# A change to a kernel

A Trainium2 kernel in Tile. Each change is traced through the code before it is run; then its result is given, and at the end why.

## The inputs

The reference program's inputs, by name, type and shape:

~~~text
x: float32 [8, 512, 256]
ctx_1024: float32 [8, 64, 256]
mask_BxSxS2_ik1: int32 [8, 512, 64]
L0_attn_W_q: float32 [256, 256]
L0_attn_W_k: float32 [256, 256]
L0_attn_W_v: float32 [256, 256]
L0_attn_W_o: float32 [256, 256]
L0_attn_W_down_kv: float32 [256, 64]
L0_attn_W_up_k: float32 [64, 256]
L0_attn_W_up_v: float32 [64, 256]
L0_ffn_W_exp: float32 [256, 1024]
L0_ffn_b_exp: float32 [1024]
L0_ffn_up_weights: float32 [10, 512, 2, 2]
L0_ffn_up_bias: float32 [1024]
L0_ffn_down_weights: float32 [10, 512, 2, 2]
L0_ffn_W_con: float32 [1024, 256]
L0_ffn_b_con: float32 [256]
L0_ffn_down_bias: float32 [256]
L1_attn_wq: float32 [1024, 256]
L1_attn_w_kv_down: float32 [128, 256]
L1_attn_w_k_up: float32 [1024, 128]
L1_attn_w_v_up: float32 [1024, 128]
L1_attn_wo: float32 [256, 1024]
L1_xattn_Wq1: float32 [256, 512]
L1_xattn_Wk1: float32 [256, 512]
L1_xattn_Wv1: float32 [256, 512]
L1_xattn_Wk2: float32 [256, 512]
L1_xattn_Wv2: float32 [256, 512]
L1_xattn_Wo: float32 [512, 256]
L1_xattn_bo: float32 [256]
L1_ffn_gamma: float32 [256]
L1_ffn_beta: float32 [256]
L1_ffn_router_w: float32 [8, 256]
L1_ffn_W1: float32 [8, 256, 1024]
L1_ffn_W2: float32 [8, 1024, 256]
~~~

## The kernel

This version passes the check below. Parts that the changes do not touch are left out, as marked.

~~~python
from contextlib import ExitStack, contextmanager
from functools import partial
import numpy as np
import concourse.bass as bass
import concourse.tile as tile
from concourse import mybir
from concourse._compat import with_exitstack
from concourse.masks import make_identity
F32 = mybir.dt.float32
I32 = mybir.dt.int32
AF = mybir.ActivationFunctionType
ALU = mybir.AluOpType
AX = mybir.AxisListType
PSUM = bass.MemoryType.PSUM
P = 128
S = 512
D = 256
S2 = 64
NT = S // P
KC = D // P
NEG = -1.0e30
LN_EPS = 1e-5
SLOT = 2048
BLK = 256
def _pipeline(units, stages, later=None):
    units = list(units)
    for step in range(len(units) + len(stages) - 1):
        for k, stage in enumerate(stages):
            if 0 <= step - k < len(units):
                stage(*units[step - k])
        if later:
            later.pop(0)()
    while later:
        later.pop(0)()
@with_exitstack
def decoder_kernel(ctx: ExitStack, tc: tile.TileContext, a: dict, out: bass.AP):
    nc = tc.nc
    NB = a["x"].shape[0]
    NE = a["mo_w1"].shape[0]
    REGION = NB * S
    NBLK = 2 * REGION // BLK + NE - 1
    ROW = D + NE + 1
    pe, act, dve, pool, sp = nc.tensor, nc.scalar, nc.vector, nc.gpsimd, nc.sync
    const = ctx.enter_context(tc.tile_pool(name="const", bufs=1))
    ring = ctx.enter_context(tc.tile_pool(name="ring", bufs=8))
    work = ctx.enter_context(tc.tile_pool(name="work", bufs=2))
    pp = {}
    @contextmanager
    def psum(name, s, t, o):
        with (
            tc.tile_pool(name=f"ps_s{name}", bufs=s, space=PSUM) as pp["s"],
            tc.tile_pool(name=f"ps_t{name}", bufs=t, space=PSUM) as pp["t"],
            tc.tile_pool(name=f"ps_o{name}", bufs=o, space=PSUM) as pp["o"],
        ):
            yield
    def phase(name):
        return tc.tile_pool(name=name, bufs=2, side="right", reuse_waits="tile")
    def slot(name):
        return ring.tile([P, SLOT], F32, tag="slot", name=name)
    def s_tile(name):
        return pp["s"].tile([P, 2, 512], F32, tag="s", name=name)
    def t_tile(name):
        return pp["t"].tile([P, 4, P], F32, tag="t", name=name)
    def o_tile(name):
        return pp["o"].tile([P, 512], F32, tag="o", name=name)
    n_evac = [0]
    def evac(dst, src):
        n_evac[0] += 1
        if n_evac[0] % 2:
            dve.tensor_copy(dst, src)
        else:
            act.copy(dst, src)
    ident = const.tile([P, P], F32, name="ident")
    make_identity(nc, ident)
    mhalf = const.tile([P, NT], F32, name="mhalf")
    pool.memset(mhalf, -0.5)
    one = const.tile([1, 1], F32, name="one")
    pool.memset(one, 1.0)
    row16 = const.tile([P, 4], F32, name="row16")
    pool.memset(row16, 0.0)
    pool.affine_select(
        out=row16, in_=row16, compare_op=ALU.not_equal, fill=1.0, base=-16, pattern=[[-32, 4]], channel_multiplier=1
    )
    aug = const.tile([P, 1], F32, name="aug")
    dve.tensor_reduce(aug, row16, AX.X, ALU.add)
    noaug = const.tile([P, 1], F32, name="noaug")
    dve.tensor_scalar(noaug, aug, -1.0, 1.0, ALU.mult, ALU.add)
    xs = [const.tile([P, NT, D], F32, name=f"x{b}") for b in range(NB)]
    def load_x(b):
        sp.dma_start(out=xs[b], in_=a["x"][b].rearrange("(i p) d -> p i d", p=P))
    load_x(0)
    def rows(w):
        return w.rearrange("(c p) n -> p c n", p=P)
    w0 = slot("w0")
    wkT = w0[:, 0:512].rearrange("p (c n) -> p c n", c=KC)
    wvT = w0[:, 512:1024].rearrange("p (c n) -> p c n", c=KC)
# ... lines 97 to 99 left out
    wupv = w0[0:64, 1792:2048]
    w1 = slot("w1")
    wq0 = w1[:, 0:1024].rearrange("p (c n) -> p c n", c=KC)
    fall, rise = w1[:, 1024:1536], w1[:, 1536:2048]
    wo0 = const.tile([P, KC, D], F32, name="wo0")
    decay = slot("decay").rearrange("p (i n) -> p i n", i=NT)
    sp.dma_start(out=wkT, in_=rows(a["l0_wkT"]))
    sp.dma_start(out=wvT, in_=rows(a["l0_wvT"]))
    sp.dma_start(out=wdown, in_=rows(a["l0_wdown"]))
    sp.dma_start(out=wq0, in_=rows(a["l0_wq"]))
    sp.dma_start(out=wupk, in_=a["l0_wupk"])
    sp.dma_start(out=wupv, in_=a["l0_wupv"])
    sp.dma_start(out=fall, in_=a["decay"][0].partition_broadcast(P))
    sp.dma_start(out=rise, in_=a["decay"][S - 1].partition_broadcast(P))
    dve.tensor_scalar(rise, rise, float(np.exp(0.01 * (S - 1))), None, ALU.mult)
    for t in (fall, rise):
        dve.tensor_scalar(t, t, noaug, aug, ALU.mult, ALU.add)
    sp.dma_start(out=decay, in_=a["decay"].rearrange("(i p) n -> p i n", p=P))
    sp.dma_start(out=wo0, in_=rows(a["l0_wo"]))
    for b in range(1, NB):
        load_x(b)
    wup = slot("wup").rearrange("p (c n) -> p c n", c=KC)
    wdnT = slot("wdnT").rearrange("p (c n) -> p c n", c=KC)
    sp.dma_start(out=wup, in_=rows(a["ff_wexp"]))
    sp.dma_start(out=wdnT, in_=rows(a["ff_wconT"]))
    upb = const.tile([P, 8], F32, name="upb")
    sp.dma_start(out=upb, in_=a["ff_upb"].rearrange("(c p) -> p c", p=P))
    dnb = const.tile([P, D], F32, name="dnb")
    dnb2 = work.tile([P, D], F32, tag="r", name="dnb2", bufs=1)
    sp.dma_start(out=dnb, in_=a["ff_bcon"].partition_broadcast(P))
    sp.dma_start(out=dnb2, in_=a["ff_dbias"].partition_broadcast(P))
    pool.tensor_tensor(dnb, dnb, dnb2, ALU.add)
    bo1 = const.tile([P, D], F32, name="bo1")
    sp.dma_start(out=bo1, in_=a["xa_bo"].partition_broadcast(P))
    ctxT = const.tile([P, KC, NB * S2], F32, name="ctxT")
    sp.dma_start(out=ctxT, in_=rows(a["ctxT"]))
    small = const.tile([P, 16], F32, name="small")
    sp.dma_start(out=small, in_=a["small"])
    hmask, rev = small[:, 0:8], small[:, 8:16]
    def transposed(dst, src, width=D):
        for c in range(width // P):
            t = t_tile("tT")
            for i in range(NT):
                pe.transpose(t[:, i, :], src[:, i, c * P : (c + 1) * P], ident)
            evac(dst[:, c, :], t.rearrange("p i n -> p (i n)"))
    def x_transposed(b):
        xT = work.tile([P, KC, S], F32, tag="xT", name="xT")
        transposed(xT, xs[b])
        return xT
    def normed(dst, r, on_act=False):
        st = work.tile([P, NT, 6], F32, tag="st", name="st")
        mv = work.tile([P, NT, 2], F32, tag="mv", name="mv")
        ve = work.tile([P, NT], F32, tag="ve", name="ve")
        rs = work.tile([P, NT], F32, tag="rs", name="rs")
        for i in range(NT):
            dve.bn_stats(st[:, i, :], r[:, i, :])
            dve.bn_aggr(mv[:, i, :], st[:, i, :])
        dve.tensor_scalar(ve, mv[:, :, 1], LN_EPS, None, ALU.add)
        pool.tensor_tensor(rs, ve, mhalf, ALU.pow)
        if on_act:
            dve.scalar_tensor_tensor(ve, mv[:, :, 0], -1.0, rs, ALU.mult, ALU.mult)
        for i in range(NT):
            if on_act:
                act.activation(dst[:, i, :], r[:, i, :], AF.Identity, bias=ve[:, i : i + 1], scale=rs[:, i : i + 1])
                continue
            dve.tensor_scalar(
                dst[:, i, :], r[:, i, :], mv[:, i, 0:1], rs[:, i : i + 1], ALU.subtract, ALU.mult
            )
    def r_tile():
        return work.tile([P, NT, D], F32, tag="r", name="r", bufs=1)
    def project_and_norm(b, lhs, w, n, plus, later=None):
        r = r_tile()
        def piece(i2):
            o = o_tile("o_out").rearrange("p (i n) -> p i n", i=2)
            for j in range(2):
                i = 2 * i2 + j
                for c in range(n):
                    pe.matmul(
                        o[:, j, :],
                        lhsT=lhs[:, c, i * P : (i + 1) * P],
                        rhs=w[:, c, :],
                        start=(c == 0),
                        stop=(c == n - 1),
                    )
            dve.tensor_tensor(r[:, 2 * i2 : 2 * i2 + 2, :], o, plus[:, 2 * i2 : 2 * i2 + 2, :], ALU.add)
            if i2 == NT // 2 - 1:
                normed(xs[b], r)
        for i2 in range(NT // 2):
            if later is None:
                piece(i2)
            else:
                later.append(partial(piece, i2))
    def p_tile(n=S, bufs=3):
        return ph.tile([P, 2, n], F32, tag="p", name="p", bufs=bufs)
    def pt_tile():
        return ph.tile([P, 2, NT, P], F32, tag="pt", name="pt")
    def col(name, n):
        return work.tile([P, n], F32, tag=name, name=name, bufs=4)
    def masked_softmax(s, p, m, n, scale, add_or_mult, sums, at):
        mx = col("mx", 2)
        nm = col("nm", 2)
        op, reduced = add_or_mult
        for j in range(2):
            dve.tensor_tensor_reduce(
                out=p[:, j, 0:n],
                in0=s[:, j, 0:n],
                in1=m,
                scale=1.0,
                scalar=-3.0e38,
                op0=op,
                op1=reduced,
                accum_out=mx[:, j : j + 1],
            )
        dve.tensor_scalar(nm, mx, -scale, None, ALU.mult)
        for j in range(2):
            act.activation(
                p[:, j, 0:n], p[:, j, 0:n], AF.Exp,
                bias=nm[:, j : j + 1], scale=scale, accum_out=sums[:, at + j : at + j + 1],
            )
    def probs_transposed(p, pt, n):
        for j in range(2):
            t = t_tile("tP")
            for k in range(n):
                pe.transpose(t[:, k, :], p[:, j, k * P : (k + 1) * P], ident)
            evac(pt[:, j, 0:n, :], t[:, 0:n, :])
    def butterfly_ops(bfly, bias_row, ahead=4):
        def in_turn(*operands):
            tc.keep_in_program_order(pool.tensor_tensor(*operands))
        def coef(name, k, at, rows_):
            w = bfly.tile([P, 512], F32, tag="coef", name="coef", bufs=ahead + 1)
            sp.dma_start(out=w[0:rows_], in_=a[name][k, at].partition_broadcast(rows_))
            return w
        def stage(name, k, ys, cross):
            stride = 2**k
            nb = 512 // stride
            to_a, to_b = cross
            for y, rows_, n in ys:
                v = y.rearrange("p c (k two s) -> p c k two s", two=2, s=stride)
                va, vb = [[v[:, c, :, j, :] for c in range(n)] for j in range(2)]
                def temp(name):
                    t = bfly.tile([P, KC, 512], F32, tag=name, name=name, bufs=1)
                    return [t[0:rows_, c].rearrange("p (k s) -> p k s", s=stride) for c in range(n)]
                def scaled_by(dst, src, w, rows_=rows_):
                    in_turn(dst, src, w[0:rows_].rearrange("p (k s) -> p k s", s=stride), ALU.mult)
                t1, t2 = temp("bt1"), temp("bt2")
                for at, dst, src in ((to_a, t1, vb), (to_b, t2, va), (0, va, va), (3, vb, vb)):
                    for c in range(n):
                        yield partial(coef, name, k, at, rows_) if c == 0 else None, partial(scaled_by, dst[c], src[c]), True
                    if at in (0, 3):
                        for c in range(n):
                            yield None, partial(in_turn, src[c], src[c], (t1 if at == 0 else t2)[c], ALU.add), False
        def stages():
            row = bias_row.unsqueeze(1)
            for k in range(10):
                yield from stage("ff_upw", k, ((wup, P, KC), (row, 1, 1)), (1, 2))
            for k in reversed(range(10)):
                yield from stage("ff_dnw", k, ((wdnT, P, KC),), (2, 1))
        waiting, coefs, last = [], 0, None
        for fetch, run, mult in stages():
            waiting.append((fetch and fetch(), run, mult))
            coefs += fetch is not None
            while coefs == ahead:
                w, run, mult = waiting.pop(0)
                if w is not None:
                    last, coefs = w, coefs - 1
                run(*([last] if mult else []))
                yield
        for w, run, mult in waiting:
            last = w if w is not None else last
            run(*([last] if mult else []))
            yield
    live = {}
    def qk_tiles():
        q = ph.tile([P, S], F32, tag="q", name="q")
        k = ph.tile([P, S], F32, tag="k", name="k")
        return q, k
    def l0_prepare(b):
        def turn(c):
            if c == 0:
                live["xT", b] = work.tile([P, KC, S], F32, tag="xT", name="xT")
            t = t_tile("tT")
            for i in range(NT):
                pe.transpose(t[:, i, :], xs[b][:, i, c * P : (c + 1) * P], ident)
            act.copy(live["xT", b][:, c, :], t.rearrange("p i n -> p (i n)"))
        def latent():
            xT = live["xT", b]
            latT = work.tile([P, S], F32, tag="lat", name="lat")
            o = t_tile("o_lat").rearrange("p i n -> p (i n)")
            for k in range(KC):
                pe.matmul(o[0:64, :], lhsT=wlat[:, k, :], rhs=xT[:, k, :], start=(k == 0), stop=(k == KC - 1))
            act.copy(latT[0:64, :], o[0:64, :])
            live["lat", b] = latT
        def values():
            latT = live["lat", b]
            v = vaug[b % 2]
            s = s_tile("s_v")
            for t in range(NT):
                pe.matmul(
                    s[:, t // 2, (t % 2) * D : (t % 2 + 1) * D],
                    lhsT=latT[0:64, t * P : (t + 1) * P],
                    rhs=wupv,
                    start=True,
                    stop=True,
                )
            act.copy(
                v[:, :, 0:272].rearrange("p i (h n) -> p i h n", n=17)[:, :, :, 0:16],
                s.rearrange("p j (i h n) -> p (j i) h n", i=2, n=16),
            )
            live["att", b] = work.tile([P, NT, D], F32, tag="att", name="att")
        return [partial(turn, 0), partial(turn, 1), latent, values]
    def l0_project(b, g):
        xT, latT = live["xT", b], live["lat", b]
        q, k = qk_tiles()
        s = s_tile("s_qk")
        for c in range(KC):
            pe.matmul(s[:, 0, :], lhsT=wq0[:, c, g * P : (g + 1) * P], rhs=xT[:, c, :], start=(c == 0), stop=(c == KC - 1))
        pe.matmul(s[:, 1, :], lhsT=wupk[:, g * P : (g + 1) * P], rhs=latT[0:64, :], start=True, stop=True)
        act.copy(q, s[:, 0, :])
        act.activation(k, s[:, 1, :], AF.Identity, bias=aug)
        live["qk", b, g] = q, k
        live["mx", b, g] = col("mx", 16).rearrange("p (i j) -> p i j", i=NT)
        live["diag", b, g] = diags[g % 2]
    def l0_maxima(b, g, i):
        q, k = live["qk", b, g]
        mx = live["mx", b, g]
        for pair in range(2):
            s = s_tile("s_sc")
            for j in range(2):
                h = 32 * (2 * pair + j)
                pe.matmul(
                    s[:, j, :], lhsT=q[h : h + 32, i * P : (i + 1) * P], rhs=k[h : h + 32, :], start=True, stop=True
                )
            for j in range(2):
# ... lines 333 to 349 left out
    def l0_shift(b, g):
# ... lines 351 to 360 left out
        for name, x, tab in (("kr", k, rise), ("kf", k, fall), ("qf", q, fall), ("qr", q, rise)):
            t = ph.tile([P, S], F32, tag=name, name=name)
# ... lines 363 to 365 left out
    def l0_probs(b, g, kt):
# ... lines 367 to 380 left out
        for s in s2:
            pt = ph.tile([P, 2, S], F32, tag="pt", name="pt", bufs=3)
# ... lines 383 to 385 left out
    def l0_values(b, g, kt):
        pts = live.pop(("pt", b, g, kt))
        if kt == 0:
            live["o", b, g] = o_tile("o_pv")
        v, o = vaug[b % 2], live["o", b, g]
        for h in range(4):
            n = (4 * g + h) * 17
            pe.matmul(
                o[32 * h : 32 * h + 32, :],
                lhsT=v[:, kt, n : n + 32],
                rhs=pts[h // 2][:, h % 2, :],
                start=(kt == 0),
                stop=(kt == NT - 1),
            )
        if kt == NT - 1:
            oT = ph.tile([P, S], F32, tag="oT", name="oT", bufs=1)
            act.copy(oT, live.pop(("o", b, g)))
            live["oT", b, g] = oT
            del live["st", b, g], live["diag", b, g]
    def l0_finish(b, g):
        oT, att = live.pop(("oT", b, g)), live["att", b]
        t = t_tile("tO")
        for i in range(NT):
            pe.transpose(t[:, i, :], oT[:, i * P : (i + 1) * P], ident)
        t = t.rearrange("p i (h n) -> p i h n", n=32)
        rsum = col("rsum", 16).rearrange("p (i h) -> p i h", i=NT)
        dve.reciprocal(rsum, t[:, :, :, 16])
        dve.tensor_tensor(
            att[:, :, g * 64 : (g + 1) * 64].rearrange("p i (h n) -> p i h n", h=4),
            t[:, :, :, 0:16],
            rsum.unsqueeze(3).to_broadcast([P, NT, 4, 16]),
            ALU.mult,
        )
    def l0_output(b):
        aT = ph.tile([P, KC, S], F32, tag="aT", name="aT", bufs=1)
        r = r_tile()
        def turn(c):
            t = t_tile("tT")
            for i in range(NT):
                pe.transpose(t[:, i, :], live["att", b][:, i, c * P : (c + 1) * P], ident)
            act.copy(aT[:, c, :], t.rearrange("p i n -> p (i n)"))
        def product(i2):
            o = t_tile("o_out").rearrange("p (j i) n -> p j (i n)", j=2)
            for j in range(2):
                i = 2 * i2 + j
                for c in range(KC):
                    pe.matmul(
                        o[:, j, :], lhsT=aT[:, c, i * P : (i + 1) * P], rhs=wo0[:, c, :], start=(c == 0), stop=(c == KC - 1)
                    )
            dve.tensor_tensor(r[:, 2 * i2 : 2 * i2 + 2, :], o, xs[b][:, 2 * i2 : 2 * i2 + 2, :], ALU.add)
            if i2 == 1:
                normed(xs[b], r, on_act=True)
        return [partial(turn, 0), partial(turn, 1), partial(product, 0), partial(product, 1)]
    with tc.tile_pool(name="bfly", bufs=1, side="right") as bfly, phase("l0_self") as ph, psum("a", 3, 1, 1):
        vaug = [ph.tile([P, NT, 288], F32, name=f"vaug{n}", bufs=1) for n in range(2)]
        mneg = ph.tile([P, NT, P], F32, name="mneg", bufs=1)
        pool.memset(mneg, 0.0)
        for n in range(2):
            pool.memset(vaug[n], 1.0)
        scored = slot("scored").rearrange("p (h n) -> p h n", h=4)
        diags = [slot(f"diag{i}").rearrange("p (i h n) -> p i h n", i=NT, h=4) for i in range(2)]
        dve.tensor_tensor(wkT, wkT, wvT, ALU.add)
        o = o_tile("o_wlat")
        for c in range(KC):
            for k in range(KC):
                pe.matmul(
                    o[:, c * 64 : (c + 1) * 64],
                    lhsT=wkT[:, k, c * P : (c + 1) * P],
                    rhs=wdown[:, k, :],
                    start=(k == 0),
                    stop=(k == KC - 1),
                )
        dve.tensor_copy(wlat.rearrange("p c n -> p (c n)"), o[:, 0 : KC * 64])
        bias_row = bfly.tile([1, 1024], F32, name="bias_row")
        sp.dma_start(out=bias_row, in_=a["ff_bexp"].rearrange("(o n) -> o n", o=1))
        butterfly = butterfly_ops(bfly, bias_row)
        units = [(b, g) for b in range(NB) for g in range(4)]
        later = []
        for piece in l0_prepare(0):
            piece()
        for u in units[:2]:
            l0_project(*u)
        for u in units[:2]:
            for i in range(NT):
                l0_maxima(*u, i)
            if u == units[0]:
                l0_shift(*u)
        l0_project(*units[2])
        for n, (b, g) in enumerate(units):
            ahead2 = units[n + 2] if n + 2 < len(units) else None
            if g == 0 and b + 1 < NB:
                later.extend(l0_prepare(b + 1))
            for kt in range(NT):
                l0_probs(b, g, kt)
                if kt:
                    l0_values(b, g, kt - 1)
                elif n:
                    l0_values(*units[n - 1], NT - 1)
                if ahead2:
                    l0_maxima(*ahead2, kt)
                if kt == 1 and n + 1 < len(units):
                    l0_shift(*units[n + 1])
                if kt == 2 and n:
                    l0_finish(*units[n - 1])
                    if g == 0:
                        later.extend(l0_output(b - 1))
                if later:
                    later.pop(0)()
                for _ in range(3 - kt % 2):
                    next(butterfly, None)
                if kt == NT - 1 and n + 3 < len(units):
                    l0_project(*units[n + 3])
        l0_values(*units[-1], NT - 1)
        l0_finish(*units[-1])
        later.extend(l0_output(NB - 1))
        for piece in later:
            piece()
        for _ in butterfly:
            pass
        o = o_tile("o_bias")
        for f in range(8):
            pe.matmul(o[:, f : f + 1], lhsT=bias_row[0:1, f * P : (f + 1) * P], rhs=one, start=True, stop=True)
        dve.tensor_tensor(upb, o[:, 0:8], upb, ALU.add)
    ctx.enter_context(psum("b", 2, 2, 2))
    wqT = slot("wqT").rearrange("p (c n) -> p c n", c=KC)
    turned = slot("turned").rearrange("p (two j n) -> p two j n", two=2, j=2)
    kd_ku = slot("kd_ku")
    wkdT = kd_ku[:, 0:256].rearrange("p (c n) -> p c n", c=KC)
    wkuT = kd_ku[:, 256:1280]
    wvuT = slot("vu")[:, 0:1024]
    woT1 = slot("woT1").rearrange("p (c n) -> p c n", c=8)
    tabs = slot("tabs")
    cs = tabs[:, 0:1024].rearrange("p (t n) -> p t n", t=2)
    causal = tabs[:, 1024:1536]
    sp.dma_start(out=wqT, in_=rows(a["at_wqT"]))
    sp.dma_start(out=wkdT, in_=rows(a["at_wkdT"]))
    sp.dma_start(out=wkuT, in_=a["at_wkuT"])
    sp.dma_start(out=wvuT, in_=a["at_wvuT"])
    sp.dma_start(out=cs[:, 0, :], in_=a["rope"][0])
    for h in range(0, P, 32):
        sp.dma_start(out=cs[h : h + 32, 1, :], in_=a["rope"][1][h ^ 32 : (h ^ 32) + 32, :])
    sp.dma_start(out=causal, in_=a["causal"])
    sp.dma_start(out=woT1, in_=rows(a["at_woT"]))
    def l0x_pre(b, i):
        if i:
            return
        xT = x_transposed(b)
        bd = work.tile([P, KC, 8, S2], F32, tag="att", name="bd")
        for c in range(KC):
            pool.tensor_tensor(
                bd[:, c],
                ctxT[:, c, b * S2 : (b + 1) * S2].unsqueeze(1).to_broadcast([P, 8, S2]),
                hmask.unsqueeze(2).to_broadcast([P, 8, S2]),
                ALU.mult,
            )
        mi = ph.tile([P, NT, S2], I32, tag="mi", name="mi")
        sp.dma_start(out=mi, in_=a["mask"][b].rearrange("(i p) k -> p i k", p=P))
        bias = ph.tile([P, NT, S2], F32, tag="bias", name="bias")
        dve.tensor_scalar(bias, mi, 1.0, 1.0e9, ALU.subtract, ALU.mult)
        v2 = ph.tile([P, 8, 32], F32, tag="v2", name="v2")
        pool.memset(v2, 0.0)
        for j in range(2):
            sp.dma_start(
                out=v2[64 * j : 64 * (j + 1), :, 16 * j : 16 * (j + 1)],
                in_=a["ctx"][b * S2 : (b + 1) * S2, :].rearrange("k (h two n) -> k h two n", two=2, n=16)[:, :, j, :],
            )
        live["xT", b], live["bd", b], live["bias", b], live["v2", b] = xT, bd, bias, v2
    def l0x_scores(b, i):
        xT, bd, bias = live["xT", b], live["bd", b], live["bias", b]
        s = s_tile("s_xs")
        for c in range(KC):
            pe.matmul(
                s[:, c, :],
                lhsT=xT[:, c, i * P : (i + 1) * P],
                rhs=bd[:, c].rearrange("p h k -> p (h k)"),
                start=True,
                stop=True,
            )
        p = p_tile().rearrange("p j n -> p (j n)")[:, 0:1024].rearrange("p (h k) -> p h k", h=16)
        mx, sums = col("mx16", 16), col("sums16", 16)
# ... lines 566 to 578 left out
    def l0x_transposes(b, i):
        p, sums = live.pop(("p", b, i))
        pf = p.rearrange("p h k -> p (h k)")
        pt = pt_tile().rearrange("p j k n -> p (j k) n")
        for c in range(2):
            t = t_tile("tP")
            for h in range(4):
                pe.transpose(t[:, h, :], pf[:, (4 * c + h) * P : (4 * c + h + 1) * P], ident)
            evac(pt[:, 4 * c : 4 * c + 4, :], t)
        live["pt", b, i] = pt, sums
    def l0x_values(b, i):
        pt, sums = live.pop(("pt", b, i))
        v2 = live["v2", b]
        o = o_tile("o_xpv")
        for h in range(8):
            pe.matmul(o[:, h * 32 : (h + 1) * 32], lhsT=pt[:, h, :], rhs=v2[:, h, :], start=True, stop=True)
        rsum = col("rsum16", 16)
        dve.reciprocal(rsum, sums)
# ... lines 597 to 599 left out
        dve.tensor_tensor(
            r[:, i, :].rearrange("p (h n) -> p h n", h=16),
            o[:, 0:D].rearrange("p (h n) -> p h n", h=16),
            rsum.unsqueeze(2).to_broadcast([P, 16, 16]),
            ALU.mult,
        )
        pool.tensor_tensor(r[:, i, :], r[:, i, :], xs[b][:, i, :], ALU.add)
        if i == NT - 1:
            normed(xs[b], r)
# ... lines 609 to 612 left out
    def big_tile(name, bufs=1):
        return ph.tile([P, 8, S], F32, tag="big", name=name, bufs=bufs)
    def ffn_up(b):
        xT = x_transposed(b)
        g = big_tile("g", 2)
        for f2 in range(4):
            s = s_tile("s_h")
            for j in range(2):
                f = 2 * f2 + j
                for c in range(KC):
                    pe.matmul(
                        s[:, j, :],
                        lhsT=wup[:, c, f * P : (f + 1) * P],
                        rhs=xT[:, c, :],
                        start=(c == 0),
                        stop=(c == KC - 1),
                    )
            for j in range(2):
                f = 2 * f2 + j
                act.activation(g[:, f, :], s[:, j, :], AF.Gelu, bias=upb[:, f : f + 1])
        xb = work.tile([P, NT, D], F32, tag="att", name="xb")
        pool.tensor_tensor(xb, xs[b], dnb.unsqueeze(1).to_broadcast([P, NT, D]), ALU.add)
        live["g", b] = g, xb
    def ffn_down(b):
        g, xb = live.pop(("g", b))
        project_and_norm(b, g, wdn, 8, xb)
    with phase("l0_ffn") as ph:
        wdn = ph.tile([P, 8, D], F32, tag="wdn", name="wdn", bufs=1)
        for f in range(0, 8, 2):
            t = t_tile("tW")
            for j in range(4):
                pe.transpose(t[:, j, :], wdnT[:, j % 2, (f + j // 2) * P : (f + j // 2 + 1) * P], ident)
            evac(wdn[:, f : f + 2, :].rearrange("p f n -> p (f n)"), t.rearrange("p j n -> p (j n)"))
        _pipeline([(b,) for b in range(NB)], [ffn_up, ffn_down])
    dram = ctx.enter_context(tc.tile_pool(name="dram", bufs=1, space=bass.MemoryType.DRAM))
    rows_in = dram.tile([NE * REGION, ROW], F32, name="rows_in")
    total = dram.tile([NB * S + P, D], F32, name="total")
    keep = ctx.enter_context(tc.tile_pool(name="routing", bufs=1))
    inumbers = keep.tile([P, NB * NT + NE], I32, name="inumbers")
    numbers = keep.tile([P, NB * NT + NE], F32, name="numbers")
    tokens_at = keep.tile([P, NB * NT + 1], F32, name="tokens_at")
    pool.iota(inumbers[:, 0 : NB * NT + 1], pattern=[[P, NB * NT + 1]], base=0, channel_multiplier=1)
    dve.tensor_copy(tokens_at, inumbers[:, 0 : NB * NT + 1])
    zero = keep.tile([P, ROW], F32, name="zero")
    pool.memset(zero, 0.0)
    dve.tensor_copy(zero[:, D + NE : D + NE + 1], tokens_at[:, NB * NT : NB * NT + 1])
    fills = rows_in.rearrange("(n r p) d -> n p r d", p=P, r=NT)
    for n in range(NE * REGION // (NT * P)):
        sp.dma_start(out=fills[n], in_=zero.unsqueeze(1).to_broadcast([P, NT, ROW]))
    def l1_prepare(b, c):
        cols = slice(c * P, (c + 1) * P)
        def share():
            xT = x_transposed(b)
            latT = work.tile([P, S], F32, tag="lat", name="lat")
            o = o_tile("o_lat")
            for k in range(KC):
                pe.matmul(o, lhsT=wkdT[:, k, :], rhs=xT[:, k, :], start=(k == 0), stop=(k == KC - 1))
            evac(latT, o)
            live["xT", b], live["lat", b] = xT, latT
        def q_and_k():
            xT, latT = live["xT", b], live["lat", b]
            s = s_tile("s_q")
            for kc in range(KC):
                pe.matmul(s[:, 0, :], lhsT=wqT[:, kc, cols], rhs=xT[:, kc, :], start=(kc == 0), stop=(kc == KC - 1))
            pe.matmul(s[:, 1, :], lhsT=wkuT[:, cols], rhs=latT, start=True, stop=True)
            qk = ph.tile([P, 2, S], F32, tag="qk", name="qk", bufs=2)
            other = turned[:, c % 2]
            dve.tensor_tensor(qk, s, cs[:, 0, :].unsqueeze(1).to_broadcast([P, 2, S]), ALU.mult)
            dve.tensor_tensor(other, s, cs[:, 1, :].unsqueeze(1).to_broadcast([P, 2, S]), ALU.mult)
            for h in range(0, P, 32):
                g = h ^ 32
                pool.dma_start(out=qk[h : h + 32], in_=other[g : g + 32], accum_op=ALU.add)
            live["qk", b, c] = qk
        def v():
            latT = live["lat", b]
            t = t_tile("t_v")
            for j in range(NT):
                pe.matmul(t[:, j, :], lhsT=latT[:, j * P : (j + 1) * P], rhs=wvuT[:, cols], start=True, stop=True)
            v = ph.tile([P, NT, P], F32, tag="vc", name="vc", bufs=3)
            act.copy(v, t)
            qk = live.pop(("qk", b, c))
            live["qkv", b, c] = qk[:, 0, :], qk[:, 1, :], v
        return ([share] if c == 0 else []) + [q_and_k, v]
    ahead = [piece for b in range(NB) for c in range(8) for piece in l1_prepare(b, c)]
    def l1_pre(b, c, i):
        if (b, c, i) == (0, 0, 0):
            for _ in range(3):
                ahead.pop(0)()
        due = {0: [], 1: [0], 2: [1], 3: []}[i] if c < 7 else {0: [0], 1: [1], 2: [2], 3: []}[i]
        for _ in due:
            if ahead:
                ahead.pop(0)()
    def scaled(p, sums, n):
        rsum = col("rsum", 4)
        dve.reciprocal(rsum[:, 0:2], sums[:, 0:2])
        for j in range(2):
            dve.tensor_scalar(p[:, j, 0:n], p[:, j, 0:n], rsum[:, j : j + 1], None, ALU.mult)
    put_off = []
    def nothing(*_):
        pass
    def l1_scores(b, c, i):
        q, k, _ = live["qkv", b, c]
# ... lines 715 to 722 left out
        sums = col("sums", 4)
# ... lines 724 to 726 left out
    def l1_transposes(b, c, i):
        pt = pt_tile()
        probs_transposed(live.pop(("p", b, c, i)), pt, i + 1)
        live["pt", b, c, i] = pt
    def out_tile(b, c, i):
        if i == 0:
            live["o", b, c] = o_tile("o_pv")
        return live["o", b, c][:, i * P : (i + 1) * P]
    def out_done(b, c, w, n, plus, then=None):
        if c == 0:
            live["aT", b] = big_tile("aT")
        aT = live["aT", b]
        evac(aT[:, c, :], live.pop(("o", b, c)))
        if c == n - 1:
            project_and_norm(b, aT, w, n, plus(), put_off)
            if then:
                then(b)
    def l1_values(b, c, i):
        pt = live.pop(("pt", b, c, i))
        _, _, v = live["qkv", b, c]
# ... lines 747 to 773 left out
    for dst, name in ((wk2, "xa_wk2"), (wv2, "xa_wv2"), (wq1, "xa_wq1"), (wk1, "xa_wk1"), (wv1, "xa_wv1"), (wo1, "xa_wo")):
        sp.dma_start(out=dst, in_=rows(a[name]))
# ... lines 776 to 788 left out
    def l1x_pre(b, c, i):
        if i:
            return
        if c == 0:
# ... lines 793 to 798 left out
            vx = work.tile([P, S], F32, tag="lat", name="vx")
# ... lines 800 to 820 left out
        v = ph.tile([P, NT, P], F32, tag="vc", name="vc")
# ... lines 822 to 824 left out
        q, k, _ = live["qkv", b, c]
        p = p_tile(S + S2, bufs=4)
        sums = col("sums", 4)
# ... lines 828 to 840 left out
    def l1x_transposes(b, c, i):
        p = live.pop(("p", b, c, i))
        pt = pt_tile()
        probs_transposed(p, pt, NT)
        t = t_tile("tP2")
        for j in range(2):
            pe.transpose(t[0:S2, j, :], p[:, j, S : S + S2], ident)
        pt2 = ph.tile([P, 2, P], F32, tag="pt2", name="pt2")
        evac(pt2[0:S2], t[0:S2, 0:2, :])
        live["pt", b, c, i] = pt, pt2
    def l1x_values(b, c, i):
        pt, pt2 = live.pop(("pt", b, c, i))
        _, _, v = live["qkv", b, c]
# ... lines 854 to 867 left out
        def plus():
            xb = work.tile([P, NT, D], F32, tag="att", name="xb")
            pool.tensor_tensor(xb, xs[b], bo1.unsqueeze(1).to_broadcast([P, NT, D]), ALU.add)
            return xb
        if i == NT - 1:
            out_done(b, c, wo1, 4, plus, routed)
    gb = keep.tile([P, 2, KC], F32, name="gb")
    sp.dma_start(out=gb[:, 0, :], in_=a["mo_gamma"].rearrange("(c p) -> p c", p=P))
    sp.dma_start(out=gb[:, 1, :], in_=a["mo_beta"].rearrange("(c p) -> p c", p=P))
    rw = keep.tile([P, KC, NE], F32, name="rw")
    sp.dma_start(out=rw, in_=rows(a["mo_rwT"]))
    ones = keep.tile([P, P], F32, name="ones")
    under = keep.tile([P, P], F32, name="under")
# ... lines 881 to 884 left out
    steps = keep.tile([P, REGION // BLK], F32, name="steps")
    region = keep.tile([P, NE], F32, name="region")
    count = keep.tile([P, NE], F32, name="count")
# ... lines 888 to 893 left out
    def e_tile(name):
        return work.tile([P, NT, NE], F32, tag=name, name=name, bufs=1)
    def e_col(name):
        return work.tile([P, NT], F32, tag=name, name=name, bufs=1)
    def over_e(c):
        return c.unsqueeze(2).to_broadcast([P, NT, NE])
    def over_i(c):
        return c.unsqueeze(1).to_broadcast([P, NT, NE])
    def route_norm(b):
        z = keep.tile([P, NT, ROW], F32, tag="zr", name="z")
        normed(z[:, :, 0:D], xs[b])
        dve.tensor_scalar(xs[b], xs[b], 2.0, None, ALU.mult)
        sp.dma_start(out=total[b * S : (b + 1) * S, :].rearrange("(i p) d -> p i d", p=P), in_=xs[b])
        live["z", b] = z
    def route_transposes(b):
        z = live["z", b]
        xnT = work.tile([P, KC, S], F32, tag="xT", name="xnT")
# ... lines 911 to 937 left out
        act.activation(pr, pr, AF.Exp, scale=1.0 / 1.5)
# ... lines 939 to 954 left out
        both, z = e_tile("both"), live["z", b]
# ... lines 956 to 959 left out
    def route_places(b):
        picks, both = live.pop(("picks", b))
# ... lines 962 to 973 left out
        for k in range(2):
            dve.tensor_tensor(hit, picks[k], rank, ALU.mult)
            dve.tensor_reduce(place, hit, AX.X, ALU.add)
            row = work.tile([P, NT], I32, tag=f"irow{k}", name="irow", bufs=2)
# ... lines 978 to 985 left out
    def routed(b):
        put_off.extend(partial(f, b) for f in (route_norm, route_transposes, route_picks, route_places))
# ... lines 988 to 993 left out
    ph = ctx.enter_context(phase("l1_experts"))
    def f_tile(name, shape):
        return ph.tile(shape, F32, name=name, bufs=1)
# ... lines 997 to 1024 left out
    itab = ph.tile([1, 2, NBLK], I32, name="itab", bufs=1)
# ... lines 1026 to 1034 left out
    def moe_load(n):
        cells = ph.tile([1, 2], I32, tag="cells", name="cells", bufs=8)
        dve.tensor_copy(cells, itab[:, :, n])
        e = sp.value_load(cells[0:1, 0:1], min_val=0, max_val=NE - 1)
        m = sp.value_load(cells[0:1, 1:2], min_val=0, max_val=NE * REGION // BLK - 1)
        w1 = slot("we1").rearrange("p (c n) -> p c n", c=KC)
        w2 = slot("we2").rearrange("p (f n) -> p f n", f=8)
        xr = ph.tile([P, BLK // P, ROW], F32, tag="xr", name="xr", bufs=5)
        sp.dma_start(out=xr, in_=by_block[bass.ds(m, 1)].rearrange("o p i d -> p (o i) d"))
        sp.dma_start(out=w1, in_=a["mo_w1"][bass.ds(e, 1)].rearrange("o (c p) n -> p (o c) n", p=P))
        sp.dma_start(out=w2, in_=a["mo_w2"][bass.ds(e, 1)].rearrange("o (f p) n -> p (o f) n", p=P))
        live["load", n] = xr, w1, w2, cells
    def moe_pre(n):
        xr = live["load", n][0]
        xnT = ph.tile([P, KC, BLK], F32, tag="xnT", name="xnT")
# ... lines 1050 to 1061 left out
    def moe_up(n):
        _, w1, _, _ = live["load", n]
        xnT = live.pop(("xnT", n))
        h = ph.tile([P, 8, BLK], F32, tag="h", name="h")
# ... lines 1066 to 1079 left out
    def moe_down(n):
        h = live.pop(("h", n))
        xr, _, w2, cells = live.pop(("load", n))
# ... lines 1083 to 1092 left out
        wt = ph.tile([P, BLK // P, NE], F32, tag="wt", name="wt", bufs=2)
        share = ph.tile([P, BLK // P], F32, tag="share", name="share", bufs=2)
        to = ph.tile([P, BLK // P], I32, tag="to", name="to", bufs=4)
# ... lines 1096 to 1102 left out
        y = ph.tile([P, BLK // P, D], F32, tag="y", name="y", bufs=3)
# ... lines 1104 to 1114 left out
    for b in range(NB):
        t = ph.tile([P, NT, D], F32, tag="last", name="last", bufs=4)
        sp.dma_start(out=t, in_=total[b * S : (b + 1) * S, :].rearrange("(i p) d -> p i d", p=P))
        y = ph.tile([P, NT, D], F32, tag="y_out", name="y_out", bufs=2)
        normed(y, t, on_act=True)
        sp.dma_start(out=out[b].rearrange("(i p) d -> p i d", p=P), in_=y)
def _shape_constants():
# ... lines 1122 to 1129 left out
    rope = np.stack([np.tile(cos.T, (2, 1)), np.tile(sin.T, (2, 1))])
# ... lines 1131 to 1137 left out
def _padded_heads(w):
    w = w.reshape(w.shape[0], -1, 16)
    return np.pad(w, ((0, 0), (0, 0), (0, 16))).reshape(w.shape[0], -1)
# ... lines 1141 to 1143 left out
    def maps(w):
        return w.transpose(0, 2, 3, 1).reshape(10, 4, 512)
# ... lines 1146 to 1159 left out
        "ff_upw": maps(i["L0_ffn_up_weights"]),
        "ff_upb": i["L0_ffn_up_bias"],
        "ff_dnw": maps(i["L0_ffn_down_weights"]),
# ... lines 1163 to 1185 left out
def kernel(**inputs):
# ... lines 1187 to 1190 left out
    for name, v in _arrays(inputs).items():
        arrays[f"in_{name}"] = v
        args[name] = nc.dram_tensor(f"in_{name}", v.shape, mybir.dt.from_np(v.dtype), kind="ExternalInput").ap()
    out = nc.dram_tensor("out_0", arrays["in_x"].shape, F32, kind="ExternalOutput").ap()
# ... lines 1195 to 1199 left out
~~~

## The check

Each version is built for the chip and then run in the instruction-level simulator with its race detector on. The run must end, and the outputs must be finite and agree with the reference within bounds. A version can fail by a data race, a semaphore race, a deadlock, NaN or inf, wrong values, a read of memory that it has not written, or a refusal by the build. The simulator fills memory that was never written with NaN and refuses most reads of bytes that still belong to an earlier tile. Tile gives a tile its slot at its first write; tiles of one tag take their slots in the order in which the code first writes them, while other ready work may be reordered; a deadlock over slots is found when the kernel is built.

## Change 1, to the kernel above

~~~diff
--- before.py
+++ after.py
@@ -118,10 +118,12 @@
     sp.dma_start(out=wo0, in_=rows(a["l0_wo"]))
     for b in range(1, NB):
         load_x(b)
-    wup = slot("wup").rearrange("p (c n) -> p c n", c=KC)
-    wdnT = slot("wdnT").rearrange("p (c n) -> p c n", c=KC)
-    sp.dma_start(out=wup, in_=rows(a["ff_wexp"]))
-    sp.dma_start(out=wdnT, in_=rows(a["ff_wconT"]))
+    wupT, wdn = slot("wupT"), slot("wdn")
+    maps_at = [
+        (wupT[32 * w : 32 * w + 8, 0:1792], wdn[32 * w : 32 * w + 8, 0:1792], wupT[64 + 32 * w : 68 + 32 * w, 0:1536])
+        for w in range(2)
+    ]
+    wupT, wdn = [t.rearrange("p (f n) -> p f n", f=8) for t in (wupT, wdn)]
     upb = const.tile([P, 8], F32, name="upb")
     sp.dma_start(out=upb, in_=a["ff_upb"].rearrange("(c p) -> p c", p=P))
     dnb = const.tile([P, D], F32, name="dnb")
@@ -222,52 +224,151 @@
             for k in range(n):
                 pe.transpose(t[:, k, :], p[:, j, k * P : (k + 1) * P], ident)
             evac(pt[:, j, 0:n, :], t[:, 0:n, :])
-    def butterfly_ops(bfly, bias_row, ahead=4):
-        def in_turn(*operands):
-            tc.keep_in_program_order(pool.tensor_tensor(*operands))
-        def coef(name, k, at, rows_):
-            w = bfly.tile([P, 512], F32, tag="coef", name="coef", bufs=ahead + 1)
-            sp.dma_start(out=w[0:rows_], in_=a[name][k, at].partition_broadcast(rows_))
-            return w
-        def stage(name, k, ys, cross):
-            stride = 2**k
-            nb = 512 // stride
-            to_a, to_b = cross
-            for y, rows_, n in ys:
-                v = y.rearrange("p c (k two s) -> p c k two s", two=2, s=stride)
-                va, vb = [[v[:, c, :, j, :] for c in range(n)] for j in range(2)]
-                def temp(name):
-                    t = bfly.tile([P, KC, 512], F32, tag=name, name=name, bufs=1)
-                    return [t[0:rows_, c].rearrange("p (k s) -> p k s", s=stride) for c in range(n)]
-                def scaled_by(dst, src, w, rows_=rows_):
-                    in_turn(dst, src, w[0:rows_].rearrange("p (k s) -> p k s", s=stride), ALU.mult)
-                t1, t2 = temp("bt1"), temp("bt2")
-                for at, dst, src in ((to_a, t1, vb), (to_b, t2, va), (0, va, va), (3, vb, vb)):
-                    for c in range(n):
-                        yield partial(coef, name, k, at, rows_) if c == 0 else None, partial(scaled_by, dst[c], src[c]), True
-                    if at in (0, 3):
-                        for c in range(n):
-                            yield None, partial(in_turn, src[c], src[c], (t1 if at == 0 else t2)[c], ALU.add), False
-        def stages():
-            row = bias_row.unsqueeze(1)
-            for k in range(10):
-                yield from stage("ff_upw", k, ((wup, P, KC), (row, 1, 1)), (1, 2))
-            for k in reversed(range(10)):
-                yield from stage("ff_dnw", k, ((wdnT, P, KC),), (2, 1))
-        waiting, coefs, last = [], 0, None
-        for fetch, run, mult in stages():
-            waiting.append((fetch and fetch(), run, mult))
-            coefs += fetch is not None
-            while coefs == ahead:
-                w, run, mult = waiting.pop(0)
-                if w is not None:
-                    last, coefs = w, coefs - 1
-                run(*([last] if mult else []))
+    def butterflies(bfly):
+        in_turn = tc.keep_in_program_order
+        names = ("ff_dnw", "ff_upw")
+        low, high, by_unit = {}, {}, {}
+        for (raw, units, pairs_), n in zip(maps_at, names):
+            raw = raw.rearrange("c (k r j) -> c k r j", k=7, r=4)
+            sp.dma_start(out=raw, in_=a[n][0:7].rearrange("k r (c j) -> c k r j", j=64))
+            high[n] = pairs_.rearrange("c (k r j) -> c k r j", k=3, r=4)
+            sp.dma_start(out=high[n], in_=a[n][7:10].rearrange("k r (c j) -> c k r j", j=P))
+            by_unit[n] = units.rearrange("c (k e p) -> c k e p", k=7, e=2)
+            for k in range(7):
+                to = by_unit[n][:, k].rearrange("c e (q r t) -> c e r q t", r=2, t=2**k)
+                of = raw[:, k].rearrange("c e (q t) -> c e q t", t=2**k)
+                other = (1, 2) if n == "ff_upw" else (2, 1)
+                for r in range(2):
+                    pool.tensor_copy(to[:, 0, r], of[:, 3 * r])
+                    pool.tensor_copy(to[:, 1, r], of[:, other[r]])
+        swap = bfly.tile([P, 7, P], F32, name="swap", bufs=1)
+        for k in range(7):
+            to = swap[:, k].rearrange("p (q r t) -> p q r t", r=2, t=2**k)
+            of = ident.rearrange("p (q r t) -> p q r t", r=2, t=2**k)
+            for r in range(2):
+                pool.tensor_copy(to[:, :, r], of[:, :, 1 - r])
+        bias = bfly.tile([P, 8], F32, name="bias_up", bufs=1)
+        sp.dma_start(out=bias, in_=a["ff_bexp"].rearrange("(c p) -> p c", p=P))
+        coefs = bfly.tile([P, 2, 160], F32, name="coefs", bufs=1)
+        own, partner, pairs = {}, {}, {}
+        for w, n in enumerate(names):
+            c = coefs[:, w, 0:112].rearrange("p (k e c) -> p k e c", k=7, e=2)
+            own[n], partner[n] = c[:, :, 0], c[:, :, 1]
+            pairs[n] = coefs[:, w, 112:160].rearrange("p (k r c) -> p k r c", k=3, r=4)
+        for _ in range(4):
+            yield
+        for w, n in enumerate(names):
+            t = t_tile("tC").rearrange("p i n -> p (i n)")
+            for k in range(7):
+                for e in range(2):
+                    at = (2 * k + e) * 8
+                    pe.transpose(t[:, at : at + 8], by_unit[n][:, k, e], ident[32 * w : 32 * w + 8, 32 * w : 32 * w + 8])
+            act.copy(coefs[:, w, 0:112], t[:, 0:112])
+            yield
+            t = t_tile("tC").rearrange("p i n -> p (i n)")
+            for k in range(3):
+                for r in range(4):
+                    at = (4 * k + r) * 4
+                    pe.transpose(t[:, at : at + 4], high[n][:, k, r], ident[64 + 32 * w : 68 + 32 * w, 64 + 32 * w : 68 + 32 * w])
+            act.copy(coefs[:, w, 112:160], t[:, 0:48])
+            yield
+        def turned(z, name):
+            for c in range(KC):
+                x = bfly.tile([P, 8, P], F32, tag="v", name="wT", bufs=2)
+                sp.dma_start(out=x.rearrange("p f n -> p (f n)"), in_=a[name][c * P : (c + 1) * P, :])
                 yield
-        for w, run, mult in waiting:
-            last = w if w is not None else last
-            run(*([last] if mult else []))
-            yield
+                yield
+                for h in range(2):
+                    t = t_tile("tW")
+                    for j in range(4):
+                        pe.transpose(t[:, j, :], x[:, 4 * h + j], ident)
+                    in_turn(act.copy(z[:, 4 * h : 4 * h + 4, c * P : (c + 1) * P], t))
+                    yield
+        def matrices(n, done):
+            stages = range(7) if n == "ff_dnw" else reversed(range(7))
+            late = []
+            last = None
+            for k in stages:
+                v = bfly.tile([P, 8, P], F32, tag="v", name="v", bufs=2)
+                for h in range(2):
+                    m = bfly.tile([P, 4, P], F32, tag="bs", name="bs", bufs=3)
+                    for j in range(4):
+                        c = 4 * h + j
+                        x = bfly.tile([P, P], F32, tag="bx", name="bx", bufs=2)
+                        in_turn(act.activation(x, swap[:, k], AF.Identity, scale=partner[n][:, k, c : c + 1]))
+                        in_turn(
+                            dve.scalar_tensor_tensor(m[:, j], ident, own[n][:, k, c : c + 1], x, ALU.mult, ALU.add)
+                        )
+                        if j % 2:
+                            if len(late) > 1 or (late and j > 1):
+                                late.pop(0)()
+                            yield
+                    def product(v=v, m=m, h=h, last=last):
+                        t = t_tile("tB")
+                        for j in range(4):
+                            pe.matmul(
+                                t[:, j, :],
+                                lhsT=m[:, j],
+                                rhs=ident if last is None else last[:, 4 * h + j],
+                                start=True,
+                                stop=True,
+                            )
+                        in_turn(act.copy(v[:, 4 * h : 4 * h + 4], t))
+                    late.append(product)
+                last = v
+            for product in late:
+                product()
+                yield
+            done.append(last)
+        def within(z, m):
+            for c in range(0, 8, 2):
+                t = t_tile("tB").rearrange("p (c i) n -> p c (i n)", c=2)
+                for j in range(2):
+                    pe.matmul(t[:, j, :], lhsT=m[:, c + j], rhs=z[:, c + j, :], start=True, stop=True)
+                in_turn(act.copy(z[:, c : c + 2, :], t))
+                yield
+        def between(n, z, k):
+            s = 1 << (k - 7)
+            for c in range(8):
+                if c & s:
+                    continue
+                block = (c // (2 * s)) * s + c % s
+                off = (1, 2) if n == "ff_upw" else (2, 1)
+                x = bfly.tile([P, 4, P], F32, tag="bs", name="bz", bufs=3).rearrange("p (r i) n -> p r (i n)", r=2)
+                for r in range(2):
+                    at = pairs[n][:, k - 7, off[r], block : block + 1]
+                    in_turn(act.activation(x[:, r], z[:, c + (s if r == 0 else 0)], AF.Identity, scale=at))
+                for r in range(2):
+                    at = pairs[n][:, k - 7, 3 * r, block : block + 1]
+                    to = z[:, c + r * s]
+                    in_turn(dve.scalar_tensor_tensor(to, to, at, x[:, r], ALU.mult, ALU.add))
+                yield
+        done = []
+        yield from turned(wdn, "ff_wconT")
+        for k in (9, 8, 7):
+            yield from between("ff_dnw", wdn, k)
+        yield from matrices("ff_dnw", done)
+        yield from within(wdn, done[0])
+        yield from turned(wupT, "ff_wexp")
+        yield from matrices("ff_upw", done)
+        t = t_tile("tB").rearrange("p i n -> p (i n)")
+        for c in range(8):
+            pe.matmul(t[:, c : c + 1], lhsT=done[1][:, c], rhs=bias[:, c : c + 1], start=True, stop=True)
+        in_turn(dve.tensor_copy(bias, t[:, 0:8]))
+        yield from within(wupT, done[1])
+        for k in (7, 8, 9):
+            yield from between("ff_upw", wupT, k)
+            s = 1 << (k - 7)
+            y = bfly.tile([P, 2, 8], F32, tag="by", name="by", bufs=2)
+            c4 = pairs["ff_upw"][:, k - 7].rearrange("p r (q t) -> p r q t", t=s)
+            b4 = bias.rearrange("p (q r t) -> p r q t", r=2, t=s)
+            y4 = y.rearrange("p e (q r t) -> p e r q t", r=2, t=s)
+            for r in range(2):
+                dve.tensor_tensor(y4[:, 0, r], b4[:, r], c4[:, 3 * r], ALU.mult)
+                dve.tensor_tensor(y4[:, 1, r], b4[:, 1 - r], c4[:, 1 + r], ALU.mult)
+            dve.tensor_tensor(bias, y[:, 0], y[:, 1], ALU.add)
+        dve.tensor_tensor(upb, upb, bias, ALU.add)
+        yield
     live = {}
     def qk_tiles():
         q = ph.tile([P, S], F32, tag="q", name="q")
@@ -456,9 +557,7 @@
                     stop=(k == KC - 1),
                 )
         dve.tensor_copy(wlat.rearrange("p c n -> p (c n)"), o[:, 0 : KC * 64])
-        bias_row = bfly.tile([1, 1024], F32, name="bias_row")
-        sp.dma_start(out=bias_row, in_=a["ff_bexp"].rearrange("(o n) -> o n", o=1))
-        butterfly = butterfly_ops(bfly, bias_row)
+        butterfly = butterflies(bfly)
         units = [(b, g) for b in range(NB) for g in range(4)]
         later = []
         for piece in l0_prepare(0):
@@ -491,8 +590,7 @@
                         later.extend(l0_output(b - 1))
                 if later:
                     later.pop(0)()
-                for _ in range(3 - kt % 2):
-                    next(butterfly, None)
+                next(butterfly, None)
                 if kt == NT - 1 and n + 3 < len(units):
                     l0_project(*units[n + 3])
         l0_values(*units[-1], NT - 1)
@@ -502,10 +600,6 @@
             piece()
         for _ in butterfly:
             pass
-        o = o_tile("o_bias")
-        for f in range(8):
-            pe.matmul(o[:, f : f + 1], lhsT=bias_row[0:1, f * P : (f + 1) * P], rhs=one, start=True, stop=True)
-        dve.tensor_tensor(upb, o[:, 0:8], upb, ALU.add)
     ctx.enter_context(psum("b", 2, 2, 2))
     wqT = slot("wqT").rearrange("p (c n) -> p c n", c=KC)
     turned = slot("turned").rearrange("p (two j n) -> p two j n", two=2, j=2)
@@ -637,12 +731,13 @@
         g, xb = live.pop(("g", b))
         project_and_norm(b, g, wdn, 8, xb)
     with phase("l0_ffn") as ph:
-        wdn = ph.tile([P, 8, D], F32, tag="wdn", name="wdn", bufs=1)
-        for f in range(0, 8, 2):
-            t = t_tile("tW")
-            for j in range(4):
-                pe.transpose(t[:, j, :], wdnT[:, j % 2, (f + j // 2) * P : (f + j // 2 + 1) * P], ident)
-            evac(wdn[:, f : f + 2, :].rearrange("p f n -> p (f n)"), t.rearrange("p j n -> p (j n)"))
+        wup = ph.tile([P, KC, 1024], F32, tag="wup", name="wup", bufs=1)
+        for h in range(2):
+            for c in range(KC):
+                t = t_tile("tW")
+                for j in range(4):
+                    pe.transpose(t[:, j, :], wupT[:, 4 * h + j, c * P : (c + 1) * P], ident)
+                evac(wup[:, c, 512 * h : 512 * (h + 1)], t.rearrange("p j n -> p (j n)"))
         _pipeline([(b,) for b in range(NB)], [ffn_up, ffn_down])
     dram = ctx.enter_context(tc.tile_pool(name="dram", bufs=1, space=bass.MemoryType.DRAM))
     rows_in = dram.tile([NE * REGION, ROW], F32, name="rows_in")
~~~

### Trace

1. The hunks in order.
- Hunk 1: ring slots `wupT`, `wdn` (tag `slot`) replace `wup`, `wdnT`. `maps_at` holds views: raw `wupT[32w:32w+8, 0:1792]`, units `wdn[32w:32w+8, 0:1792]`, pairs `wupT[64+32w:68+32w, 0:1536]`. Both slots are then viewed [P,8,256].
- Hunk 2: `butterflies` replaces `butterfly_ops`. New `bfly` tiles are `swap`, `bias_up`, `coefs` and tags `v` (2), `bs` (3), `bx` (2), `by` (2). PSUM tag `t` gets new users.
- Hunk 3: the `bias_row` load is removed.
- Hunk 4: one `next` per kt trip.
- Hunk 5: the `o_bias` matmuls are removed.
- Hunk 6: `wup` [P,2,1024] in `ph` is made by transposing `wupT`, and `wdn` is used directly.

2. Ring slots. w0, w1, decay, wupT, wdn, scored, diag0 and diag1 are 8 of 8, the same count as before. Slots `wqT` to `woT1` need five releases: w0, w1, scored and both diags end with phase a, and decay is read only in left-out lines. `wdn` lives until `ffn_down`, and `tabs` is not needed before layer 1, so no cycle shows.

3. Staged coefficients, written before read?
- `raw` is fully written by a DMA of [8,7,4,64], which is 1792 elements. `high` is [4,3,4,128], which is 1536.
- `by_unit` is [8,7,2,128]. The pool copies write e=0,1 and r=0,1 for every k. At k=0, q=64 and t=1; at k=6, q=1 and t=64. Both sides match.
- The copies stay on the same partitions, 0–7 for w=0 and 32–39 for w=1, so no Q7 core reads another core's write.
- `turned(wdn)` overwrites the units and `turned(wupT)` overwrites raw and pairs. Both come later in program order than the tC transposes, on the same tiles, so Tile orders them as write-after-read.

4. Are the tC transposes legal?
- The low transposes read from partitions 0 and 32 with `ident[32w:32w+8, ...]`. The high ones read from 64 and 96 with matching ident rows. The Trainium skill's TensorE page lists 0/32/64/96 as legal row positions, so the 96 start is allowed.
- Each tC tile receives writes from one row tile only, since there is a new `t_tile` per group. Reuse of the single bank waits on the ACT copy.
- Columns written are 0:112 (14×8) and 0:48 (12×4), and exactly those are copied. Layouts (k e c) and (k r c) match `at`.

5. PSUM tag `t`, bufs=1 in `psum("a", 3, 1, 1)`. Does any t tile stay open across a `yield`? tC, tW and tB are each written and evacuated before the next yield. The `t` tiles in `l0_finish`, `turn`, `latent` and `product` also close inside their function. Each tile is 512 fp32, one bank. Every matmul uses `start=True, stop=True` on its own columns, and start clears bits, not data, so nothing accumulates wrongly.

6. Tag `v`, bufs=2, by hand. Stage tiles are V0..V6, first written in product(k,0). The `late` order:
- Stage 0, h=0: `late` is empty and P00 is appended.
- h=1: j=1 has length 1, so no pop. j=3 pops P00, then P01 is appended.
- Stage 1, h=0: j=3 pops P01. h=1: j=3 pops P10.
- Length never exceeds 1 at a test. After the loop only P61 remains and runs.

The first write of V2 (P20) needs V0 free. Its last reader is P11, popped at stage 2 h=0, ahead of P20. V0 and V1 take the slots of the two `wT` tiles, which were fully read earlier.

After the down matrices V6 is read by `within(wdn, done[0])`, which precedes `turned(wupT)`. The first `wT` needs V5's slot (last read by P61) and the second needs V6's. Both releases lie earlier in program order.

7. Tags `bs`, `bx`, `by`. The m of (k,h) is read by its product during the writing of the next m, so two are live out of 3. `bz` and `bx` are written by ACT and read by DVE at once. The chains from `keep_in_program_order` follow program order, and every slot release found so far lies earlier in that order, so no cycle forms.

8. Arithmetic, low stages. The old up rule was a' = c0·a + c1·b, b' = c2·a + c3·b. The old down rule was a' = c0·a + c2·b, b' = c1·a + c3·b.
- m[p,q] = own[p]·δ + partner[p]·swap[p,q], and matmul applies mᵀ.
- Down: `other=(2,1)`, so the a row has partner c2 and the b row has c1, giving m = D_k. With stages 0..6, V = m6ᵀ…m0ᵀ. `within` applies Vᵀ = D0…D6, so D6 acts first. After `between` 9, 8, 7 this is the old reversed order.
- Up: `other=(1,2)`, so m = U_k. With stages 6..0, V = m0ᵀ…m6ᵀ and Vᵀ = U6…U0, so U0 acts first, as before.
- Pair index: chunk c holds pairs 64c..64c+63 with j = q·2^k+t, which matches `(c j)` with j=64.

9. Arithmetic, high stages.
- The pair index is block·128+p. For s=1, c=0,2,4,6 gives blocks 0,1,2,3. For s=2, c=0,1,4,5 gives 0,1,2,3. For s=4, c=0..3 gives 0..3.
- x[0] = c_off0·z[c+s] and x[1] = c_off1·z[c]. Both are taken before the in-place DVE updates with c0 and c3. `off` gives (1,2) for up and (2,1) for down, agreeing with step 8.

10. Bias.
- `bias[p,c]` is loaded by DMA and multiplied by `done[1][:,c]`ᵀ into t[:,0:8], then copied back.
- For the high stages, y0[r] = b[r]·c[3r] and y1[r] = b[1−r]·c[1+r]. This gives a' = c0·a + c1·b and b' = c3·b + c2·a. c4's (q t) equals the block index.
- `upb += bias` replaces the removed matmul block, whose waits were only Tile's own data edges.

11. Layouts at the consumers.
- `turned` puts z[p,f,c·128+d'] = W[c·128+d', f·128+p], covering all 8×256. This is the old `wdn[:, f, :]` layout that `project_and_norm` reads.
- Hunk 6 writes `wup[:, c, 512h:512h+512]` for all c and h, and does so before `ffn_up` reads it.

12. Engines and operands.
- GpSimd touches SBUF only. Each DVE operation has at most one PSUM input, and `scalar_tensor_tensor` inputs and pointer scalars all start at partition 0.
- The pool copies have 3 free dims, as do `y4` slices with 2.
- The Identity activation with a [P,1] pointer scale is an operand form the ScalarE page describes.

13. SBUF.
- Old `bfly`: coef 5×2048 + bt1 and bt2 2×4096 + bias_row 4096 = 22,528 B.
- New `bfly`: swap 3584 + coefs 1280 + v 8192 + bs 6144 + bx 1024 + bias and by at most 384 padded, about 20,600 B. It shrinks.
- `wup` is 8192 B, equal to the old `wdn`.

14. Yields: 4+4+8+12+29+4+8+29+4+12+1 = 115. Whatever the unit loop does not consume is drained by `for _ in butterfly` inside the same `with` block.

15. Weighing. No certain fault was found: coverage, slot order and stage order all close. The riskiest new access is the overwrite of the staged coefficients in `wdn` and `wupT` by `turned`. It is closed by the pool copies and the tC transposes standing earlier in program order on those tiles. The residual risk is a build refusal of the small transposes at partition 96 or of the strided DMAs. The forecast is a pass.

Verdict before the run: it passes the check (chance of passing: 77 in 100).

### Result

The version passed the check. It also gave the right result on a Trainium2 chip.

## Why change 1 passed

A near version failed with a data race:

~~~text
PsumBankConflict: PSUM bank conflict (core 0): PE WRITE(tC_595) and the earlier PE WRITE(tC_595) both use PSUM bank 6, partitions 0-31, and nothing orders them: the earlier instruction is PE instruction #182 and engine PE is only synchronized with PE instructions through #158. PSUM collision: two Tensor Engine matmuls from different row tiles (stationary operands at SBUF partitions 0 and 64, tiling mode 32x128) write the same PSUM bank quadrant (partitions 0-127 and 0-127) without ordering. The PE array runs different row tiles of one tiling mode concurrently; on trn2 this is NRT error 1004 (PSUM_COLLISION) at 4 or more fp32 columns per matmul and silently wrong sums at 1-2 columns.
[cut]
~~~

From that version to this one:

~~~diff
--- before.py
+++ after.py
@@ -264,9 +264,12 @@
                     at = (2 * k + e) * 8
                     pe.transpose(t[:, at : at + 8], by_unit[n][:, k, e], ident[32 * w : 32 * w + 8, 32 * w : 32 * w + 8])
+            act.copy(coefs[:, w, 0:112], t[:, 0:112])
+            yield
+            t = t_tile("tC").rearrange("p i n -> p (i n)")
             for k in range(3):
                 for r in range(4):
-                    at = 112 + (4 * k + r) * 4
+                    at = (4 * k + r) * 4
                     pe.transpose(t[:, at : at + 4], high[n][:, k, r], ident[64 + 32 * w : 68 + 32 * w, 64 + 32 * w : 68 + 32 * w])
-            act.copy(coefs[:, w], t[:, 0:160])
+            act.copy(coefs[:, w, 112:160], t[:, 0:48])
             yield
         def turned(z, name):
~~~

The place most likely to break is the group of small `tC` transposes that bring the staged coefficients into PSUM. For w=0 the `by_unit` operands start at SBUF partition 0 and the `high` operands at 64. For w=1 they start at 32 and 96. These are different row tiles of the PE array.

The near version wrote both groups into one `tC` tile, at columns 0:112 and 112:160 of one bank. The message names two PE writes to `tC_595` in bank 6 with stationary operands at partitions 0 and 64, which are the w=0 starts. It states the deciding rule: different row tiles of one tiling mode run concurrently and must not write one bank quadrant unordered. The Trainium skill's PSUM page agrees and leaves that ordering to software. Disjoint columns do not help.

This version puts `act.copy(coefs[:, w, 0:112], t[:, 0:112])` and a second `t_tile("tC")` between the groups. Tag `t` has one buffer under `psum("a", 3, 1, 1)`, so the second tile waits for the first one's release. That release follows the ACT copy, which follows all 14 low transposes. The 12 high transposes, 4 columns each, therefore start after them. The near version on a chip: not run. This version gave the right result on one.

The trace in hindsight. Step 4 decided it: one row tile per `tC` tile, with reuse of the bank waiting on the ACT copy.

Step 3 is right that the copies stay on partitions 0–7 for w=0 and 32–39 for w=1: `maps_at` gives raw and units the same 8 partitions, and the copies read `raw`, which a DMA wrote. Step 12 miscounts: the pool copies have 2 free dims, not 3, since `to[:, 0, r]`, `of[:, 3 * r]` and the `swap` slices `to[:, :, r]` leave only q and t after the partition dim. Step 5's "Every matmul uses `start=True, stop=True`" holds for the new matmuls only; `latent` and the `product` of `l0_output` accumulate in `t` tiles with `start=(k == 0)` and `start=(c == 0)`, unchanged by this diff.

Step 15 ranked the overwrite by `turned` as riskiest; the near run points to the `tC` bank. Step 2 rested on left-out lines for `decay`. The pass settles the doubts about partition 96 and the strided DMAs.

To carry over. When a change adds PE transposes or matmuls on fewer than 128 partitions, list each operand's start partition and check that different row tiles of one tiling mode never write one PSUM bank quadrant unordered. Disjoint columns are not enough; a separate bank or quadrant, or a wait (as on an evacuating copy) or an explicit drain between the writes, is needed.
